# A change to a kernel

A Trainium2 kernel in raw Bass. Each change is traced through the code before it is run; then its result is given, and at the end why.

## The inputs

The reference program's inputs, by name, type and shape:

~~~text
x: float32 [1250, 1024]
src: int32 [20000]
dst: int32 [20000]
L0_gnn_W: float32 [1024, 1024]
L0_gnn_a: float32 [1, 2048]
L0_mix_w_query_left: float32 [1024, 1024]
L0_mix_w_query_right: float32 [1024, 1024]
L0_mix_w_key: float32 [1024, 1024]
L0_mix_w_value: float32 [1024, 1024]
L0_ffn_gate_W: float32 [1024, 8]
L0_ffn_gate_b: float32 [8]
L0_ffn_expert_W: float32 [8, 1024, 1024]
L0_ffn_expert_b: float32 [8, 1024]
~~~

## The kernel

This version passes the check below. Parts that the changes do not touch are left out, as marked.

~~~python
from contextlib import ExitStack
import concourse.bass as bass
from concourse import mybir
def gps_layer(nc, x, src, dst, gnn_W, gnn_a, w_ql, w_qr, w_key, w_value, gate_W, gate_b, expert_W, expert_b, out):
    f32, f32r = mybir.dt.float32, mybir.dt.float32r
    f16, i32, i16 = mybir.dt.float16, mybir.dt.int32, mybir.dt.int16
    ALU, ACT, AX = mybir.AluOpType, mybir.ActivationFunctionType, mybir.AxisListType
    P = 128
    N, D = x.shape
    E = src.shape[0]
    NE = expert_b.shape[0]
    NT = (N + P - 1) // P
    KB = D // P
    HALF = 512
    NH = D // HALF
    MB = HALF // P
    ROWS = [min(P, N - t * P) for t in range(NT)]
    EP = 125
    EC = E // EP
    assert EP * EC == E
    NB = 7
    CK = 4
    GE = CK * P
    NG = (E + NT * GE) // GE
    NG += NG % 2
    NC = NG * CK
    NW = (N + 3) // 4 * 4
    NEG_SLOPE, GNN_EPS, LN_EPS, GATE_EPS, W_THRES, TOPK = 0.1, 1e-5, 1e-5, 1e-4, 0.1, 2
    NBLK = (TOPK * N + NE * P) // P
    NSLOT = NBLK + 1
    AT_ONCE = 3
    F32_MAX = 3.4028234e38
    SCOLS = [(c, min(HALF, NW - c)) for c in range(0, NW, HALF)]
    base = (nc.sbuf_base + 31) // 32 * 32
    RING, BIG, ACC, RAW, QT, SMALL = 0, 16384, 36864, 47104, 49152, 52224
    ctx = ExitStack()
    with ctx:
        def at(name, word, shape, dt=f32):
            return nc.alloc_sbuf_tensor_at(name, shape, dt, offset=base + 4 * word)
        small_at = [SMALL]
        def small(name, shape, dt=f32):
            words = 1
            for s in shape[1:]:
                words *= s
            t = at(name, small_at[0], shape, dt)
            small_at[0] += (words + 7) // 8 * 8
            assert base + 4 * small_at[0] <= nc.sbuf_usable_end
            return t
        def sem(name):
            return ctx.enter_context(nc.semaphore(name))
# ... lines 51 to 56 left out
        UPPER = [sum(KB - i for i in range(m)) * P for m in range(KB)]
        NUP = UPPER[-1] + P
        LOWER = {}
# ... lines 60 to 62 left out
        NLOW = len(LOWER) * P
# ... lines 64 to 105 left out
        HS = 8
        hot_r = at("hot_r", QT, [P, HS, P], f16)
        hot_c = at("hot_c", QT + 512, [P, HS, 2, NC], f16)
        QE = QT + 512 + HS * NC
# ... lines 110 to 120 left out
        x_in = at("x_in", QT, [P, 2, D])
# ... lines 122 to 131 left out
        EX = BIG + 3 * KB * D
# ... lines 133 to 135 left out
        y = at("y", EX + 3 * D, [P, D])
        bias = at("bias", EX + 4 * D, [P, 2, D])
        assert EX + 6 * D <= RAW
        EARLY = (SMALL - RAW) // D
        x2 = [at(f"x2_{t}", RAW + t * D if t < EARLY else RING + (t - EARLY) * D, [P, D]) for t in range(NT)]
        y_lower = [at(f"y_lower{t}", RING + (NT - EARLY + t) * D, [P, D]) for t in range(NT)]
        y_higher = [at(f"y_higher{t}", BIG + t * D, [P, D]) for t in range(NT)]
        G = RAW
        def gate(name, shape, dt=f32):
            nonlocal G
            words = 1
            for d in shape[1:]:
                words *= d
            t = at(name, G, shape, dt)
            G += (words + 7) // 8 * 8
            assert G <= SMALL
            return t
        g_p = gate("g_p", [P, NT, NE])
        g_key = gate("g_key", [P, NT, NE])
# ... lines 155 to 163 left out
        g_t = gate("g_t", [P, NT])
# ... lines 165 to 174 left out
        tok = gate("tok", [P, NT])
        valid = gate("valid", [P, NT])
        tokv = gate("tokv", [P, NT])
        tri2 = gate("tri2", [P, P])
        io16 = gate("io16", [P, P], f16)
        tok_r = gate("tok_r", [P, 2 * NT, P], f16)
        tok_c = gate("tok_c", [P, 2 * NT, NSLOT], f16)
        ident = small("ident", [P, P])
        ones = small("ones", [P, P])
        stats = small("stats", [P, 2, 6])
        mvx = small("mvx", [P, 2, 2])
# ... lines 186 to 195 left out
        d_tab = small("d_tab", [P, NC], f16)
        g_first = small("g_first", [P, NT + 1], i32)
        gb = small("gb", [P, NE])
        w12 = small("w12", [P, 2, NT])
        pos12 = small("pos12", [P, 2, NT], i32)
        bounds = small("bounds", [P, NE + 1], i32)
        tok_of = small("tok_of", [P, NSLOT], i32)
        tok_now = small("tok_now", [P, 1], i32)
        hexp = small("hexp", [P, 1])
        rank = small("rank", [P, NE])
        ps = ctx.enter_context(nc.psum_tensor("ps", [P, 8, HALF], f32))
        kv_d = nc.dram_tensor("kv_d", (D, D), f32).ap()
        mix_d = nc.dram_tensor("mix_d", (N, D), f32).ap()
        x2_d = nc.dram_tensor("x2_d", (N, D), f32).ap()
        xn2_d = nc.dram_tensor("xn2_d", (N, D), f32).ap()
        y_d = nc.dram_tensor("y_d", ((NBLK + 1) * P, D), f32).ap()
        def half(w, h):
            return w.rearrange("(k p) n -> p k n", p=P)[:, :, h * HALF:(h + 1) * HALF]
        CH = [half(w_value, 0), half(w_key, 0), half(w_key, 1), half(w_value, 1), half(w_key, 0), half(w_key, 1),
              half(w_ql, 0), half(w_qr, 0), half(w_ql, 1), half(w_qr, 1), half(kv_d, 0), half(kv_d, 1),
              half(gnn_W, 0), half(gnn_W, 1)]
        C_KV, C_W, C_EXP = 10, 12, 14
        UNITS = 4
        owner, first = [], {}
        def phase(name, owners):
            first[name] = len(owner)
            owner.extend(owners)
        G_PIECES = []
# ... lines 224 to 230 left out
        LOW_KEYS = list(LOWER)
        LOW_BANKS = [LOW_KEYS[i:i + 4] for i in range(0, len(LOW_KEYS), 4)]
# ... lines 233 to 254 left out
        def released(n):
            return (s_free_act if owner[n] == "act" else s_free_dve), owner[:n + 1].count(owner[n])
        def qt_job(t, i):
            return first["QTMIX"] + (0 if t == 0 else 4 * t - 2) + i
        def mix_job(t, h):
            return first["QTMIX"] + (4 + 4 * t if t < NT - 1 else 4 * NT - 2) + h
# ... lines 261 to 279 left out
        s_x2s = [sem(f"s_x2s{i}") for i in range(2)]
        s_var, s_sd = sem("s_var"), sem("s_sd")
        s_xn2d = [sem(f"s_xn2d{i}") for i in range(2)]
        s_gate_used, s_gate, s_gexp = sem("s_gate_used"), sem("s_gate"), sem("s_gexp")
        s_tri2, s_gtot, s_gtotp, s_toks, s_tokp, s_route = (sem(n) for n in (
            "s_tri2", "s_gtot", "s_gtotp", "s_toks", "s_tokp", "s_route"))
        s_er = [sem(f"s_er{k}") for k in range(KB)]
        s_w12 = sem("s_w12")
        s_bias = [sem(f"s_bias{i}") for i in range(2)]
        s_ehi, s_elo = sem("s_ehi"), sem("s_elo")
        s_gx, s_tok, s_tok_in, s_tr, s_lhi, s_llo, s_mm, s_ye, s_ys, s_rest = (sem(n) for n in (
            "s_gx", "s_tok", "s_tok_in", "s_tr", "s_lhi", "s_llo", "s_mm", "s_ye", "s_ys", "s_rest"))
        s_x2r, s_fin, s_finw = sem("s_x2r"), sem("s_fin"), sem("s_finw")
        s_y12 = [[sem(f"s_y12_{c}_{t}") for t in range(NT)] for c in range(2)]
        s_out = sem("s_out")
        s_chain = sem("s_chain")
        s_pool = sem("s_pool")
        block = ctx.enter_context(nc.Block())
# ... lines 298 to 303 left out
        GNN_END = gnn_job[NT - 1] + 3
        def place_chunks(phase_no, m):
            i, total = phase_no * KB + m - MB, 2 * NH * KB - MB
            if i < 0:
                return range(0)
            return range(EC * i // total, EC * (i + 1) // total)
        @block.sync
        def _(sp):
            def load_unit(u):
                c, r = divmod(u, UNITS)
                if u >= 2:
                    sp.wait_ge(s_wlo, u - 1)
                sp.dma_start(w_raw[:, u % 2], CH[c][:, 2 * r:2 * r + 2, :]).then_inc(s_raw[u % 2], 16)
# ... lines 317 to 356 left out
            for t in range(NT + 1):
                if t < NT:
                    if t >= 2:
                        sp.wait_ge(s_x2s[t % 2], 16 * (t // 2))
                    sp.dma_start(mix_in[0:ROWS[t], t % 2, :], mix_d[t * P:t * P + ROWS[t], :]).then_inc(s_mx[t % 2], 16)
                    sp.dma_start(x_in[0:ROWS[t], t % 2, :], x[t * P:t * P + ROWS[t], :]).then_inc(s_mx[t % 2], 16)
                if t == 0:
                    sp.wait_ge(s_full, first["H1"] + NT)
                    sp.dma_start(gw[:, :, :], gate_W.rearrange("(k p) e -> p k e", p=P)).then_inc(s_gw, 16)
                    sp.dma_start(gb[:, :], gate_b.rearrange("(o e) -> o e", o=1).partition_broadcast(P)).then_inc(s_gw, 16)
                if t >= 1:
                    i = t - 1
                    sp.wait_ge(s_xn2, NT + i + 1)
                    sp.dma_start(xn2_d[i * P:i * P + ROWS[i], :], xn2[0:ROWS[i], i % 2, :]).then_inc(s_xn2d[i % 2], 16)
                    sp.dma_start(x2_d[i * P:i * P + ROWS[i], :], x_in[0:ROWS[i], i % 2, :]).then_inc(s_x2s[i % 2], 16)
            def load_expert(e, running=None):
                for k in range(KB):
                    if running is not None and k == AT_ONCE:
                        sp.wait_ge(s_gx, first_block[running] * 16 + 32)
                    if e >= 1:
                        sp.wait_ge(s_elo, KB * (e - 1) + k + 1)
                    sp.dma_start(e_raw[k][:, :], expert_W[e, k * P:(k + 1) * P, :]).then_inc(s_er[k], 16)
            def load_x2(tiles):
                for t in tiles:
                    sp.dma_start(x2[t][0:ROWS[t], :], x2_d[t * P:t * P + ROWS[t], :]).then_inc(s_x2r, 16)
            def load_bias(e):
                sp.dma_start(bias[:, e % 2, :], expert_b[e:e + 1, :].partition_broadcast(P)).then_inc(s_bias[e % 2], 16)
            sp.wait_ge(s_x2, NT)
            sp.wait_ge(s_full, GNN_END)
            load_expert(0)
            load_bias(0)
            load_bias(1)
            load_expert(1)
            sp.sem_inc(s_ys, 16)
            sp.wait_ge(s_route, 1)
            first_block = [sp.value_load(bounds[0:1, e:e + 1], min_val=0, max_val=NBLK) for e in range(NE + 1)]
            for e in range(NE):
                if e + 2 < NE:
                    load_expert(e + 2, running=e)
                if 1 <= e < NE - 1:
                    load_bias(e + 1)
                if e == NE - 1:
                    sp.wait_ge(s_rest, (NBLK + 1) * 16)
                with sp.Fori(first_block[e], first_block[e + 1]) as i:
                    sp.wait_ge(s_ye, i * 2 + 4)
                    sp.dma_start(y_d[bass.ds(i * P, P), :], y[:, :]).then_inc(s_ys, 16)
                    if e < NE - 1:
                        sp.sem_inc(s_rest, 16)
                if e == 2:
                    for i in range(2):
                        sp.wait_ge(s_xn2d[i], 16 * (NT // 2))
                    with sp.Fori(first_block[NE - 1], NBLK + 1) as i:
                        sp.dma_start(y_d[bass.ds(i * P, P), :], xn2_d[0:P, :]).then_inc(s_rest, 16)
                if e == NE - 3:
                    sp.wait_ge(s_w12, 1)
                    for i in range(2):
                        sp.wait_ge(s_x2s[i], 16 * (NT // 2))
                    load_x2(range(EARLY))
                if e == NE - 2:
                    load_x2(range(EARLY, NT))
            for t in range(NT):
                sp.wait_ge(s_finw, t + 1)
                sp.dma_start(out[t * P:t * P + ROWS[t], :], x2[t][0:ROWS[t], :]).then_inc(s_out, 16)
            sp.wait_ge(s_out, 16 * NT)
        @block.gpsimd
        def _(pool):
            nc.gpsimd.memset(ident[:, :], 0.0).then_inc(s_pool, 1)
            nc.gpsimd.memset(ones[:, :], 1.0).then_inc(s_const, 1)
            pool.wait_ge(s_pool, 1)
            nc.gpsimd.affine_select(out=ident[:, :], in_=ident[:, :], compare_op=ALU.not_equal, fill=1.0,
                                    base=0, pattern=[[-1, P]], channel_multiplier=1).then_inc(s_const, 1)
            nc.gpsimd.iota(rank[:, :], [[-1, NE]], base=NE, channel_multiplier=0,
                           allow_small_or_imprecise_dtypes=True).then_inc(s_const, 1)
            nc.gpsimd.memset(tri[:, :], 0.0).then_inc(s_pool, 1)
            pool.wait_ge(s_pool, 2)
            nc.gpsimd.affine_select(out=tri[:, :], in_=tri[:, :], compare_op=ALU.is_ge, fill=1.0,
# ... lines 433 to 484 left out
            for k in range(KB):
                pool.wait_ge(s_ehi, k + 1)
                nc.gpsimd.tensor_tensor(e_lo[0][:, k, :], e_raw[k][:, :], e_hi[0][:, k, :].bitcast(f32),
                                        ALU.subtract).then_inc(s_elo, 1)
            pool.wait_ge(s_route, 1)
            for i in range(2):
                pool.wait_ge(s_xn2d[i], 16 * (NT // 2))
            n_blocks = pool.value_load(bounds[0:1, NE:NE + 1], min_val=NE, max_val=NBLK)
            def gather(i):
                nc.gpsimd.tensor_copy(tok_now[:, :], tok_of[:, bass.ds(i, 1)]).then_inc(s_tok, 1)
                pool.wait_ge(s_tok, i + 1)
                pool.sem_inc(s_tok_in, 1)
                nc.gpsimd.indirect_dma_start(out=gx[:, :], out_offset=None, in_=xn2_d,
                                             in_offset=bass.IndirectOffsetOnAxis(ap=tok_now[:, :], axis=0)).then_inc(s_gx, 16)
            def gather_y(c, rows):
                for t in range(NT):
                    nc.gpsimd.indirect_dma_start(out=rows[t][0:ROWS[t], :], out_offset=None, in_=y_d,
                                                 in_offset=bass.IndirectOffsetOnAxis(ap=pos12[0:ROWS[t], c, t:t + 1], axis=0)
                                                 ).then_inc(s_y12[c][t], 16)
            gather(0)
            with pool.Fori(1, n_blocks + 1) as i:
                pool.wait_ge(s_tr, i * 2)
                gather(i)
            last_expert = pool.value_load(bounds[0:1, NE - 1:NE], min_val=NE - 1, max_val=NBLK - 1)
            pool.wait_ge(s_ys, last_expert * 16 + 16)
            pool.sem_inc(s_tok_in, 1)
            pool.wait_ge(s_mm, last_expert * 3)
            pool.sem_inc(s_tok_in, 1)
            pool.wait_ge(s_rest, (NBLK + 1) * 16)
            gather_y(0, y_lower)
            pool.wait_ge(s_ys, n_blocks * 16 + 16)
            pool.wait_ge(s_mm, n_blocks * 3)
            pool.sem_inc(s_tok_in, 1)
            gather_y(1, y_higher)
        @block.scalar
        def _(act):
            def split_hi(u):
                c, r = divmod(u, UNITS)
                act.wait_ge(s_raw[u % 2], 16 * (u // 2 + 1))
                if u == UNITS:
                    act.wait_ge(s_pos, 1)
                if c >= 2 and r == 0 and c in ring_free:
                    act.wait_ge(s_full, ring_free[c])
                nc.scalar.copy(w_hi[c % 2][:, 2 * r:2 * r + 2, :], w_raw[:, u % 2]).then_inc(s_whi, 1)
            def evac(n, dst_ap, rows=P, cols=HALF):
                act.wait_ge(s_full, n + 1)
                i = nc.scalar.copy(dst_ap, ps[0:rows, n % NB, 0:cols])
                if owner[n] == "act":
                    i.then_inc(s_free_act, 1)
                else:
                    i.then_inc(s_hi, 1)
# ... lines 536 to 654 left out
            def expert_hi(e):
                for k in range(KB):
                    act.wait_ge(s_er[k], 16 * (e + 1))
                    nc.scalar.copy(e_hi[e % 2][:, k, :], e_raw[k][:, :]).then_inc(s_ehi, 1)
            def block_hi(i, g):
                act.wait_ge(s_tr, i * 2 + (g + 1))
                nc.scalar.copy(lt_hi[:, MB * g:MB * g + MB, :],
                               ps[:, 4 + g, :].rearrange("p (b c) -> p b c", c=P)).then_inc(s_lhi, 1)
# ... lines 663 to 681 left out
        def _(dve):
            chained = [0]
            def link(i):
                chained[0] += 1
                i.then_inc(s_chain, 1)
                dve.wait_ge(s_chain, chained[0])
            def split_lo(u):
                c, r = divmod(u, UNITS)
                dve.wait_ge(s_whi, u + 1)
                nc.vector.tensor_tensor(w_lo[c % 2][:, 2 * r:2 * r + 2, :], w_raw[:, u % 2],
                                        w_hi[c % 2][:, 2 * r:2 * r + 2, :].bitcast(f32), ALU.subtract).then_inc(s_wlo, 1)
            hi_count = [0]
            def evac_lo(n, dst_ap, src_ap, hi_ap):
                hi_count[0] += 1
                dve.wait_ge(s_hi, hi_count[0])
                nc.vector.tensor_tensor(dst_ap, src_ap, hi_ap.bitcast(f32), ALU.subtract).then_inc(s_free_dve, 1)
            def norm_stats(t):
                w, v = ROWS[t], mvx[0:ROWS[t], t % 2, :]
                dve.wait_ge(s_x[t], 16)
                for g in range(2):
                    i = nc.vector.bn_stats(stats[0:w, g, :], acc[0:w, t, g * HALF:(g + 1) * HALF])
                link(i)
                link(nc.vector.bn_aggr(v, stats[0:w, :, :].rearrange("p a b -> p (a b)")))
                nc.vector.tensor_copy(mean[0:w, t:t + 1], v[:, 0:1])
                nc.vector.tensor_scalar(v[:, 1:2], v[:, 1:2], LN_EPS, None, ALU.add).then_inc(s_var, 1)
                dve.wait_ge(s_var, t + 1)
            def normalise(t):
                w = ROWS[t]
                dve.wait_ge(s_sd, t + 1)
                link(nc.vector.reciprocal(nt2[0:w, :], sdx[0:w, t % 2:t % 2 + 1]))
                link(nc.vector.scalar_tensor_tensor(nt1[0:w, :], nt2[0:w, :], nt2[0:w, :], mvx[0:w, t % 2, 1:2], ALU.mult, ALU.mult))
                link(nc.vector.tensor_scalar(nt1[0:w, :], nt1[0:w, :], -0.5, 1.5, ALU.mult, ALU.add))
                link(nc.vector.tensor_tensor(rstd[0:w, t:t + 1], nt1[0:w, :], nt2[0:w, :], ALU.mult))
                nc.vector.tensor_scalar(acc[0:w, t, :], acc[0:w, t, :], mean[0:w, t:t + 1], rstd[0:w, t:t + 1],
                                        ALU.subtract, ALU.mult).then_inc(s_xn, 1)
# ... lines 717 to 728 left out
            V = nc.vector
            def gram_lo(i):
                m, lo, w = G_PIECES[i]
                off, n = UPPER[m] + lo - m * P, first["G"] + i
                evac_lo(n, gu_lo[:, off:off + w], ps[:, n % NB, 0:w], gu_hi[:, off:off + w])
# ... lines 734 to 779 left out
            def place_hot(j):
                if j >= HS:
                    dve.wait_ge(s_ph_used, j - HS + 1)
                s = j % HS
                V.tensor_scalar(hot_r[e_, s, :], iota16[e_, 0:P], pos_lo[e_, j:j + 1], None, ALU.is_equal)
                for i, v in enumerate((src1, dlo)):
                    last = V.tensor_scalar(hot_c[e_, s, i, :], iota16[e_, :], pos_hi[e_, j:j + 1], v[e_, j:j + 1],
                                           ALU.is_equal, ALU.mult)
                last.then_inc(s_ph, 1)
# ... lines 789 to 840 left out
            def mix_out(t):
                w = ROWS[t]
                for h in range(NH):
                    n = mix_job(t, h)
                    dve.wait_ge(s_full, n + 1)
                    nc.vector.tensor_copy(acc[0:w, t, h * HALF:(h + 1) * HALF], ps[0:w, n % NB, :]).then_inc(s_free_dve, 1)
# ... lines 847 to 875 left out
            def scores(t):
                z = att[:, t % 2]
                if t == 0:
                    dve.wait_ge(s_free_act, released(first["AL"] + len(SCOLS) - 1)[1])
                if t >= 2:
                    dve.wait_ge(s_atthi, t - 1)
                    dve.wait_ge(s_attlo, t - 1)
                    dve.wait_ge(s_sum, t - 1)
                link(nc.vector.tensor_tensor(z, al_bc[:, t * P:(t + 1) * P].unsqueeze(1).to_broadcast([P, NT, P]),
                                             ar[:, :].unsqueeze(2).to_broadcast([P, NT, P]), ALU.add))
                nc.vector.scalar_tensor_tensor(z, z, NEG_SLOPE, z, ALU.mult, ALU.max).then_inc(s_z, 1)
# ... lines 887 to 902 left out
            def weights(t):
                w, z = ROWS[t], att[:, t % 2]
                dve.wait_ge(s_e, t + 1)
                nc.vector.scalar_tensor_tensor(z[:, :, 0:w], z[:, :, 0:w], F32_MAX, cnt[:, :, t * P:t * P + w],
                                               ALU.min, ALU.mult).then_inc(s_att, 1)
# ... lines 908 to 954 left out
            def over_experts(v):
                return v.unsqueeze(2).to_broadcast([P, NT, NE])
            def over_tiles(v):
                return v.unsqueeze(1).to_broadcast([P, NT, NE])
# ... lines 959 to 963 left out
            S = sc[:, :, :]
# ... lines 965 to 968 left out
            def choose(pick, scores):
                link(V.tensor_tensor(g_key[:, :, :], scores, over_experts(g_m[:, :]), ALU.is_ge))
                link(V.tensor_tensor(g_key[:, :, :], g_key[:, :, :], over_tiles(rank[:, :]), ALU.mult))
                link(V.tensor_reduce(g_t[:, :], g_key[:, :, :], AX.X, ALU.max))
                link(V.tensor_tensor(pick, g_key[:, :, :], over_experts(g_t[:, :]), ALU.is_equal))
# ... lines 974 to 976 left out
            choose(g_two[:, :, :], g_s2[:, :, :])
            V.tensor_scalar(valid[:, :], tok[:, :], float(N), None, ALU.is_lt)
            link(V.tensor_tensor(g_mask[:, :, :], g_one[:, :, :], g_two[:, :, :], ALU.add))
            V.tensor_tensor(tokv[:, :], tok[:, :], valid[:, :], ALU.mult)
            link(V.tensor_tensor(g_in[:, :, :], g_mask[:, :, :].rearrange("p t e -> p e t"),
                                 valid[:, :].unsqueeze(1).to_broadcast([P, NE, NT]), ALU.mult))
            flat2 = g_in[:, :, :].rearrange("p a b -> p (a b)")
            link(V.tensor_tensor_scan(g_run[:, :, :].rearrange("p a b -> p (a b)"), flat2, flat2, 0.0, ALU.add, ALU.max))
            link(V.memset(g_ends[:, :], 0.0))
            link(V.tensor_copy(g_ends[:, 1:NE + 1], g_run[:, :, NT - 1]))
            V.tensor_tensor(g_tot[:, :], g_ends[:, 1:NE + 1], g_ends[:, 0:NE], ALU.subtract).then_inc(s_gtot, 1)
            dve.wait_ge(s_gtotp, 1)
            link(V.tensor_scalar(g_nbi[:, :], ps[:, 7, NE:2 * NE], float(P - 1), None, ALU.add))
# ... lines 990 to 1011 left out
            for c in range(2):
                C2 = slice(c * NT, (c + 1) * NT)
                V.tensor_tensor(tok_r[:, C2, :], io16[:, :].unsqueeze(1).to_broadcast([P, NT, P]),
                                p_lo[:, c, :].unsqueeze(2).to_broadcast([P, NT, P]), ALU.is_equal)
                link(V.tensor_tensor(tok_c[:, C2, :], io16[:, 0:NSLOT].unsqueeze(1).to_broadcast([P, NT, NSLOT]),
                                     p_hi[:, c, :].unsqueeze(2).to_broadcast([P, NT, NSLOT]), ALU.is_equal))
                V.tensor_tensor(tok_c[:, C2, :], tok_c[:, C2, :], tokv[:, :].unsqueeze(2).to_broadcast([P, NT, NSLOT]),
                                ALU.mult).then_inc(s_toks, 1)
            dve.wait_ge(s_tokp, 1)
            V.tensor_copy(tok_of[:, :], ps[:, 7, 0:NSLOT]).then_inc(s_route, 1)
            dve.sem_inc(s_ye, 2)
            def expert_lo(e):
                for k in range(KB):
                    dve.wait_ge(s_ehi, KB * e + k + 1)
                    V.tensor_tensor(e_lo[e % 2][:, k, :], e_raw[k][:, :], e_hi[e % 2][:, k, :].bitcast(f32),
                                    ALU.subtract).then_inc(s_elo, 1)
            def block_lo(i, g):
                dve.wait_ge(s_lhi, i * 2 + (g + 1))
                V.tensor_tensor(lt_lo[:, MB * g:MB * g + MB, :], ps[:, 4 + g, :].rearrange("p (b c) -> p b c", c=P),
                                lt_hi[:, MB * g:MB * g + MB, :].bitcast(f32), ALU.subtract).then_inc(s_llo, 1)
            for g in range(2):
                block_lo(0, g)
            dve.wait_ge(s_gexp, 1)
            link(V.tensor_reduce(g_t[:, :], g_p[:, :, :], AX.X, ALU.add))
            link(V.reciprocal(g_t[:, :], g_t[:, :]))
            link(V.tensor_tensor(g_p[:, :, :], g_p[:, :, :], over_experts(g_t[:, :]), ALU.mult))
            link(V.tensor_scalar(g_p[:, :, :], g_p[:, :, :], W_THRES, None, ALU.max))
            for c, pick in enumerate((g_one, g_two)):
                link(V.tensor_tensor(g_key[:, :, :], g_p[:, :, :], pick[:, :, :], ALU.mult))
                link(V.tensor_reduce(w12[:, c, :], g_key[:, :, :], AX.X, ALU.add))
            link(V.tensor_tensor(g_t[:, :], w12[:, 0, :], w12[:, 1, :], ALU.add))
            link(V.reciprocal(g_t[:, :], g_t[:, :]))
            link(V.tensor_scalar(g_t[:, :], g_t[:, :], 1.0 / TOPK, None, ALU.mult))
            V.tensor_tensor(w12[:, :, :], w12[:, :, :], g_t[:, :].unsqueeze(1).to_broadcast([P, 2, NT]), ALU.mult).then_inc(s_w12, 1)
            first_block = [dve.value_load(bounds[0:1, e:e + 1], min_val=0, max_val=NBLK) for e in range(NE + 1)]
            for e in range(NE):
                if e + 1 < NE:
                    expert_lo(e + 1)
                dve.wait_ge(s_bias[e % 2], 16 * (e // 2 + 1))
                with dve.Fori(first_block[e], first_block[e + 1]) as i:
                    block_lo(i + 1, 0)
                    dve.wait_ge(s_ys, i * 16 + 16)
                    for h in range(NH):
                        c = slice(h * HALF, (h + 1) * HALF)
                        dve.wait_ge(s_mm, i * 3 + (2 + h))
                        V.tensor_tensor(y[:, c], ps[:, h, :], bias[:, e % 2, c], ALU.add).then_inc(s_ye, 1)
                    block_lo(i + 1, 1)
            dve.wait_ge(s_x2r, 16 * NT)
            for t in range(NT):
                v = x2[t][0:ROWS[t], :]
                dve.wait_ge(s_y12[0][t], 16)
                V.scalar_tensor_tensor(v, y_lower[t][0:ROWS[t], :], w12[0:ROWS[t], 0, t:t + 1], v, ALU.mult, ALU.add).then_inc(s_fin, 1)
            for t in range(NT):
                v = x2[t][0:ROWS[t], :]
                dve.wait_ge(s_fin, t + 1)
                dve.wait_ge(s_y12[1][t], 16)
                V.scalar_tensor_tensor(v, y_higher[t][0:ROWS[t], :], w12[0:ROWS[t], 1, t:t + 1], v, ALU.mult, ALU.add).then_inc(s_finw, 1)
        @block.tensor
        def _(pe):
            def bank_free(n):
                if n >= NB:
                    pe.wait_ge(*released(n - NB))
            def chunk_ready(c):
                pe.wait_ge(s_wlo, UNITS * (c + 1))
            def three(o, lh, ll, rh, rl, k, last_k):
                nc.tensor.matmul(o, lh, rh, start=(k == 0), stop=False)
                nc.tensor.matmul(o, lh, rl, start=False, stop=False)
                return nc.tensor.matmul(o, ll, rh, start=False, stop=(k == last_k))
            def gram_piece(i, t):
                m, lo, w = G_PIECES[i]
                r = ROWS[t]
                a, b = (v[0:r, t, m * P:(m + 1) * P] for v in (xn_hi, xn_lo))
                c, d = (v[0:r, t, lo:lo + w] for v in (xn_hi, xn_lo))
                last = three(ps[:, i % NB, 0:w], a, b, c, d, t, NT - 1)
                if t == NT - 1:
                    last.then_inc(s_full, 1)
# ... lines 1088 to 1108 left out
            def place_edges(j):
                pe.wait_ge(s_ph, j + 1)
                if j == 0:
                    pe.wait_ge(s_pos, 1)
                s = j % HS
                nc.tensor.matmul(ps[:, 7, 0:2 * NC], hot_r[0:EP, s, :], hot_c[0:EP, s, :, :].rearrange("p a b -> p (a b)"),
                                 start=(j == 0), stop=(j == EC - 1)).then_inc(s_ph_used, 1)
            def gram(k, m, part):
                if k <= m:
                    off = UPPER[k] + (m - k) * P
                    return (gu_hi, gu_lo)[part][:, off:off + P]
                off = LOWER[(k, m)]
                return (gl_hi, gl_lo)[part][:, off:off + P]
# ... lines 1122 to 1150 left out
            def transposes(n, tile, g, w):
                for b in range(MB):
                    last = nc.tensor.transpose(ps[:, n % NB, b * P:b * P + w], tile[0:w, (MB * g + b) * P:(MB * g + b + 1) * P],
                                               ident[0:w, 0:w])
                last.then_inc(s_full, 1)
# ... lines 1156 to 1161 left out
            def nodes_times_chunk(c, name, start_job):
                for t in range(NT):
                    n, w = start_job + t, ROWS[t]
                    bank_free(n)
                    for k in range(KB):
                        if t == 0 and k % 2 == 0:
                            pe.wait_ge(s_wlo, UNITS * c + k // 2 + 1)
                        last = three(ps[0:w, n % NB, :], xt_hi[:, k, t * P:t * P + w], xt_lo[:, k, t * P:t * P + w],
                                     w_hi[c % 2][:, k, :], w_lo[c % 2][:, k, :], k, KB - 1)
                    last.then_inc(s_full, 1)
# ... lines 1172 to 1175 left out
            def q_transposes(t):
                pe.wait_ge(*released(first["QR1"] + t))
                for g in range(2):
                    n = qt_job(t, g)
                    bank_free(n)
                    transposes(n, acc[:, t, :], g, ROWS[t])
# ... lines 1182 to 1274 left out
            def block_transposes(g):
                for b in range(MB):
                    k = MB * g + b
                    last = nc.tensor.transpose(ps[:, 4 + g, b * P:(b + 1) * P], gx[:, k * P:(k + 1) * P], ident[:, :])
                last.then_inc(s_tr, 1)
            pe.wait_ge(s_route, 1)
            first_block = [pe.value_load(bounds[0:1, e:e + 1], min_val=0, max_val=NBLK) for e in range(NE + 1)]
            pe.wait_ge(s_gx, 16)
            for g in range(2):
                block_transposes(g)
            for e in range(NE):
                pe.wait_ge(s_elo, KB * (e + 1))
                with pe.Fori(first_block[e], first_block[e + 1]) as i:
                    for g in range(2):
                        pe.wait_ge(s_llo, i * 2 + (g + 1))
                        for h in range(NH):
                            c = slice(h * HALF, (h + 1) * HALF)
                            if g == 0:
                                pe.wait_ge(s_ye, i * 2 + (1 + h))
                            for k in range(MB * g, MB * g + MB):
                                last = three(ps[:, h, :], lt_hi[:, k, :], lt_lo[:, k, :], e_hi[e % 2][:, k, c], e_lo[e % 2][:, k, c],
                                             k, KB - 1)
                            if g == 1 or h == 1:
                                last.then_inc(s_mm, 1)
                        if g == 0:
                            pe.wait_ge(s_gx, i * 16 + 32)
                        block_transposes(g)
_INS = ["x", "src", "dst", "L0_gnn_W", "L0_gnn_a", "L0_mix_w_query_left", "L0_mix_w_query_right", "L0_mix_w_key",
        "L0_mix_w_value", "L0_ffn_gate_W", "L0_ffn_gate_b", "L0_ffn_expert_W", "L0_ffn_expert_b"]
def kernel(**inputs):
    import numpy as np
    import concourse.bacc as bacc
    from concourse.bass_utils import run_bass_kernel_spmd
    nc = bacc.Bacc("TRN2", target_bir_lowering=False, num_devices=1)
    arrays, args = {}, []
    for name in _INS:
        a = np.ascontiguousarray(inputs[name])
        arrays["in_" + name] = a
        args.append(nc.dram_tensor("in_" + name, a.shape, mybir.dt.from_np(a.dtype), kind="ExternalInput").ap())
    y = nc.dram_tensor("out_0", inputs["x"].shape, mybir.dt.float32, kind="ExternalOutput").ap()
    gps_layer(nc, *args, y)
    r = run_bass_kernel_spmd(nc, [arrays], core_ids=[0])
    return r.results[0]["out_0"]
~~~

## The check

Each version is built for the chip and then run in the instruction-level simulator with its race detector on. The run must end, and the outputs must be finite and agree with the reference within bounds. A version can fail by a data race, a semaphore race, a deadlock, NaN or inf, wrong values, a read of memory that it has not written, or a refusal by the build. The simulator fills memory that was never written with NaN and refuses most reads of bytes that still belong to an earlier tile. The race detector takes semaphore waits and drains, with what follows from them, as order. Queue order serves between TensorE's matmuls and transposes, except in the row-tile case below; on another engine it does not order a compute instruction's write after an earlier compute instruction's read, whatever the distance. It also counts as data races, when nothing orders them, two engines on one PSUM bank and 32-partition quadrant, reads included; two matmuls from different row tiles of one tiling mode into one bank and quadrant; and two Pool instructions in which different Q7 cores both read or both write the same 16 partitions, the cores being counted from each operand's start partition. A wait on an engine's compute instruction covers its earlier compute instructions. Most reads of SBUF or PSUM bytes last written under another tensor's name are refused, padding included.

## Change 1, to the kernel above

~~~diff
--- before.py
+++ after.py
@@ -3,7 +3,7 @@
 from concourse import mybir
 def gps_layer(nc, x, src, dst, gnn_W, gnn_a, w_ql, w_qr, w_key, w_value, gate_W, gate_b, expert_W, expert_b, out):
     f32, f32r = mybir.dt.float32, mybir.dt.float32r
-    f16, i32, i16 = mybir.dt.float16, mybir.dt.int32, mybir.dt.int16
+    f16, bf16, i32, i16 = mybir.dt.float16, mybir.dt.bfloat16, mybir.dt.int32, mybir.dt.int16
     ALU, ACT, AX = mybir.AluOpType, mybir.ActivationFunctionType, mybir.AxisListType
     P = 128
     N, D = x.shape
@@ -42,6 +42,8 @@
             words = 1
             for s in shape[1:]:
                 words *= s
+            if dt == f16:
+                words = (words + 1) // 2
             t = at(name, small_at[0], shape, dt)
             small_at[0] += (words + 7) // 8 * 8
             assert base + 4 * small_at[0] <= nc.sbuf_usable_end
@@ -136,19 +138,18 @@
         y = at("y", EX + 3 * D, [P, D])
         bias = at("bias", EX + 4 * D, [P, 2, D])
         assert EX + 6 * D <= RAW
-        EARLY = (SMALL - RAW) // D
-        x2 = [at(f"x2_{t}", RAW + t * D if t < EARLY else RING + (t - EARLY) * D, [P, D]) for t in range(NT)]
-        y_lower = [at(f"y_lower{t}", RING + (NT - EARLY + t) * D, [P, D]) for t in range(NT)]
-        y_higher = [at(f"y_higher{t}", BIG + t * D, [P, D]) for t in range(NT)]
+        res = at("res", SMALL - D, [P, D])
         G = RAW
         def gate(name, shape, dt=f32):
             nonlocal G
             words = 1
             for d in shape[1:]:
                 words *= d
+            if dt in (f16, bf16):
+                words = (words + 1) // 2
             t = at(name, G, shape, dt)
             G += (words + 7) // 8 * 8
-            assert G <= SMALL
+            assert G <= SMALL - D
             return t
         g_p = gate("g_p", [P, NT, NE])
         g_key = gate("g_key", [P, NT, NE])
@@ -179,6 +180,12 @@
         io16 = gate("io16", [P, P], f16)
         tok_r = gate("tok_r", [P, 2 * NT, P], f16)
         tok_c = gate("tok_c", [P, 2 * NT, NSLOT], f16)
+        tok_s = gate("tok_s", [P, 2 * NT, NSLOT], bf16)
+        tok_w = gate("tok_w", [P, 2 * NT, 3, NSLOT], bf16)
+        w_part = gate("w_part", [P, 3, 2 * NT], bf16)
+        w_rest = gate("w_rest", [P, 2 * NT])
+        slot_f = gate("slot_f", [P, NSLOT])
+        slot_e = gate("slot_e", [P, NSLOT])
         ident = small("ident", [P, P])
         ones = small("ones", [P, P])
         stats = small("stats", [P, 2, 6])
@@ -196,19 +203,20 @@
         d_tab = small("d_tab", [P, NC], f16)
         g_first = small("g_first", [P, NT + 1], i32)
         gb = small("gb", [P, NE])
-        w12 = small("w12", [P, 2, NT])
+        w12 = small("w12", [P, 2 * NT])
         pos12 = small("pos12", [P, 2, NT], i32)
         bounds = small("bounds", [P, NE + 1], i32)
         tok_of = small("tok_of", [P, NSLOT], i32)
+        row_of = small("row_of", [P, NSLOT], i32)
+        w_slot = small("w_slot", [P, NSLOT])
         tok_now = small("tok_now", [P, 1], i32)
+        row_now = small("row_now", [P, 1], i32)
         hexp = small("hexp", [P, 1])
         rank = small("rank", [P, NE])
         ps = ctx.enter_context(nc.psum_tensor("ps", [P, 8, HALF], f32))
         kv_d = nc.dram_tensor("kv_d", (D, D), f32).ap()
         mix_d = nc.dram_tensor("mix_d", (N, D), f32).ap()
-        x2_d = nc.dram_tensor("x2_d", (N, D), f32).ap()
         xn2_d = nc.dram_tensor("xn2_d", (N, D), f32).ap()
-        y_d = nc.dram_tensor("y_d", ((NBLK + 1) * P, D), f32).ap()
         def half(w, h):
             return w.rearrange("(k p) n -> p k n", p=P)[:, :, h * HALF:(h + 1) * HALF]
         CH = [half(w_value, 0), half(w_key, 0), half(w_key, 1), half(w_value, 1), half(w_key, 0), half(w_key, 1),
@@ -284,14 +292,13 @@
         s_tri2, s_gtot, s_gtotp, s_toks, s_tokp, s_route = (sem(n) for n in (
             "s_tri2", "s_gtot", "s_gtotp", "s_toks", "s_tokp", "s_route"))
         s_er = [sem(f"s_er{k}") for k in range(KB)]
-        s_w12 = sem("s_w12")
+        s_wtab, s_wsum, s_wslot = sem("s_wtab"), sem("s_wsum"), sem("s_wslot")
         s_bias = [sem(f"s_bias{i}") for i in range(2)]
         s_ehi, s_elo = sem("s_ehi"), sem("s_elo")
-        s_gx, s_tok, s_tok_in, s_tr, s_lhi, s_llo, s_mm, s_ye, s_ys, s_rest = (sem(n) for n in (
-            "s_gx", "s_tok", "s_tok_in", "s_tr", "s_lhi", "s_llo", "s_mm", "s_ye", "s_ys", "s_rest"))
-        s_x2r, s_fin, s_finw = sem("s_x2r"), sem("s_fin"), sem("s_finw")
-        s_y12 = [[sem(f"s_y12_{c}_{t}") for t in range(NT)] for c in range(2)]
-        s_out = sem("s_out")
+        s_gx, s_tok, s_tr, s_lhi, s_llo, s_mm, s_ye = (sem(n) for n in (
+            "s_gx", "s_tok", "s_tr", "s_lhi", "s_llo", "s_mm", "s_ye"))
+        s_passed = sem("s_passed")
+        s_row, s_res, s_sum2, s_sc = sem("s_row"), sem("s_res"), sem("s_sum2"), sem("s_sc")
         s_chain = sem("s_chain")
         s_pool = sem("s_pool")
         block = ctx.enter_context(nc.Block())
@@ -368,7 +375,7 @@
                     i = t - 1
                     sp.wait_ge(s_xn2, NT + i + 1)
                     sp.dma_start(xn2_d[i * P:i * P + ROWS[i], :], xn2[0:ROWS[i], i % 2, :]).then_inc(s_xn2d[i % 2], 16)
-                    sp.dma_start(x2_d[i * P:i * P + ROWS[i], :], x_in[0:ROWS[i], i % 2, :]).then_inc(s_x2s[i % 2], 16)
+                    sp.dma_start(out[i * P:i * P + ROWS[i], :], x_in[0:ROWS[i], i % 2, :]).then_inc(s_x2s[i % 2], 16)
             def load_expert(e, running=None):
                 for k in range(KB):
                     if running is not None and k == AT_ONCE:
@@ -376,9 +383,6 @@
                     if e >= 1:
                         sp.wait_ge(s_elo, KB * (e - 1) + k + 1)
                     sp.dma_start(e_raw[k][:, :], expert_W[e, k * P:(k + 1) * P, :]).then_inc(s_er[k], 16)
-            def load_x2(tiles):
-                for t in tiles:
-                    sp.dma_start(x2[t][0:ROWS[t], :], x2_d[t * P:t * P + ROWS[t], :]).then_inc(s_x2r, 16)
             def load_bias(e):
                 sp.dma_start(bias[:, e % 2, :], expert_b[e:e + 1, :].partition_broadcast(P)).then_inc(s_bias[e % 2], 16)
             sp.wait_ge(s_x2, NT)
@@ -387,37 +391,18 @@
             load_bias(0)
             load_bias(1)
             load_expert(1)
-            sp.sem_inc(s_ys, 16)
             sp.wait_ge(s_route, 1)
             first_block = [sp.value_load(bounds[0:1, e:e + 1], min_val=0, max_val=NBLK) for e in range(NE + 1)]
-            for e in range(NE):
+            for e in range(NE - 1):
                 if e + 2 < NE:
                     load_expert(e + 2, running=e)
-                if 1 <= e < NE - 1:
+                if e >= 1:
+                    sp.wait_ge(s_ye, first_block[e] * 2 + 2)
                     load_bias(e + 1)
-                if e == NE - 1:
-                    sp.wait_ge(s_rest, (NBLK + 1) * 16)
-                with sp.Fori(first_block[e], first_block[e + 1]) as i:
-                    sp.wait_ge(s_ye, i * 2 + 4)
-                    sp.dma_start(y_d[bass.ds(i * P, P), :], y[:, :]).then_inc(s_ys, 16)
-                    if e < NE - 1:
-                        sp.sem_inc(s_rest, 16)
-                if e == 2:
-                    for i in range(2):
-                        sp.wait_ge(s_xn2d[i], 16 * (NT // 2))
-                    with sp.Fori(first_block[NE - 1], NBLK + 1) as i:
-                        sp.dma_start(y_d[bass.ds(i * P, P), :], xn2_d[0:P, :]).then_inc(s_rest, 16)
-                if e == NE - 3:
-                    sp.wait_ge(s_w12, 1)
-                    for i in range(2):
-                        sp.wait_ge(s_x2s[i], 16 * (NT // 2))
-                    load_x2(range(EARLY))
-                if e == NE - 2:
-                    load_x2(range(EARLY, NT))
-            for t in range(NT):
-                sp.wait_ge(s_finw, t + 1)
-                sp.dma_start(out[t * P:t * P + ROWS[t], :], x2[t][0:ROWS[t], :]).then_inc(s_out, 16)
-            sp.wait_ge(s_out, 16 * NT)
+            sp.wait_ge(s_sc, first_block[NE] * 16 + 16)
+            sp.sem_inc(s_passed, 1)
+            for i in range(2):
+                sp.wait_ge(s_x2s[i], 16 * (NT // 2))
         @block.gpsimd
         def _(pool):
             nc.gpsimd.memset(ident[:, :], 0.0).then_inc(s_pool, 1)
@@ -489,33 +474,35 @@
             pool.wait_ge(s_route, 1)
             for i in range(2):
                 pool.wait_ge(s_xn2d[i], 16 * (NT // 2))
-            n_blocks = pool.value_load(bounds[0:1, NE:NE + 1], min_val=NE, max_val=NBLK)
+            first_block = [pool.value_load(bounds[0:1, e:e + 1], min_val=0, max_val=NBLK) for e in range(NE + 1)]
             def gather(i):
                 nc.gpsimd.tensor_copy(tok_now[:, :], tok_of[:, bass.ds(i, 1)]).then_inc(s_tok, 1)
                 pool.wait_ge(s_tok, i + 1)
-                pool.sem_inc(s_tok_in, 1)
+                pool.sem_inc(s_passed, 1)
                 nc.gpsimd.indirect_dma_start(out=gx[:, :], out_offset=None, in_=xn2_d,
                                              in_offset=bass.IndirectOffsetOnAxis(ap=tok_now[:, :], axis=0)).then_inc(s_gx, 16)
-            def gather_y(c, rows):
-                for t in range(NT):
-                    nc.gpsimd.indirect_dma_start(out=rows[t][0:ROWS[t], :], out_offset=None, in_=y_d,
-                                                 in_offset=bass.IndirectOffsetOnAxis(ap=pos12[0:ROWS[t], c, t:t + 1], axis=0)
-                                                 ).then_inc(s_y12[c][t], 16)
             gather(0)
-            with pool.Fori(1, n_blocks + 1) as i:
-                pool.wait_ge(s_tr, i * 2)
-                gather(i)
-            last_expert = pool.value_load(bounds[0:1, NE - 1:NE], min_val=NE - 1, max_val=NBLK - 1)
-            pool.wait_ge(s_ys, last_expert * 16 + 16)
-            pool.sem_inc(s_tok_in, 1)
-            pool.wait_ge(s_mm, last_expert * 3)
-            pool.sem_inc(s_tok_in, 1)
-            pool.wait_ge(s_rest, (NBLK + 1) * 16)
-            gather_y(0, y_lower)
-            pool.wait_ge(s_ys, n_blocks * 16 + 16)
-            pool.wait_ge(s_mm, n_blocks * 3)
-            pool.sem_inc(s_tok_in, 1)
-            gather_y(1, y_higher)
+            pool.wait_ge(s_wslot, 1)
+            nc.gpsimd.memset(res[:, :], 0.0).then_inc(s_pool, 1)
+            pool.wait_ge(s_pool, 5)
+            pool.sem_inc(s_sc, 16)
+            for e in range(NE):
+                pool.wait_ge(s_sc, first_block[e] * 16 + 16)
+                pool.sem_inc(s_passed, 1)
+                with pool.Fori(first_block[e], first_block[e + 1]) as i:
+                    nc.gpsimd.tensor_copy(row_now[:, :], row_of[:, bass.ds(i, 1)]).then_inc(s_row, 1)
+                    pool.wait_ge(s_row, i + 1)
+                    pool.sem_inc(s_passed, 1)
+                    nc.gpsimd.indirect_dma_start(out=res[:, :], out_offset=None, in_=out,
+                                                 in_offset=bass.IndirectOffsetOnAxis(ap=row_now[:, :], axis=0),
+                                                 bounds_check=N - 1, oob_is_err=False).then_inc(s_res, 16)
+                    pool.wait_ge(s_tr, i * 2 + 2)
+                    gather(i + 1)
+                    pool.wait_ge(s_sum2, i + 1)
+                    pool.sem_inc(s_passed, 1)
+                    nc.gpsimd.indirect_dma_start(out=out, out_offset=bass.IndirectOffsetOnAxis(ap=row_now[:, :], axis=0),
+                                                 in_=y[:, :], in_offset=None,
+                                                 bounds_check=N - 1, oob_is_err=False).then_inc(s_sc, 16)
         @block.scalar
         def _(act):
             def split_hi(u):
@@ -977,7 +964,7 @@
             choose(g_two[:, :, :], g_s2[:, :, :])
             V.tensor_scalar(valid[:, :], tok[:, :], float(N), None, ALU.is_lt)
             link(V.tensor_tensor(g_mask[:, :, :], g_one[:, :, :], g_two[:, :, :], ALU.add))
-            V.tensor_tensor(tokv[:, :], tok[:, :], valid[:, :], ALU.mult)
+            V.scalar_tensor_tensor(tokv[:, :], tok[:, :], 1.0, valid[:, :], ALU.add, ALU.mult)
             link(V.tensor_tensor(g_in[:, :, :], g_mask[:, :, :].rearrange("p t e -> p e t"),
                                  valid[:, :].unsqueeze(1).to_broadcast([P, NE, NT]), ALU.mult))
             flat2 = g_in[:, :, :].rearrange("p a b -> p (a b)")
@@ -1013,12 +1000,13 @@
                 C2 = slice(c * NT, (c + 1) * NT)
                 V.tensor_tensor(tok_r[:, C2, :], io16[:, :].unsqueeze(1).to_broadcast([P, NT, P]),
                                 p_lo[:, c, :].unsqueeze(2).to_broadcast([P, NT, P]), ALU.is_equal)
-                link(V.tensor_tensor(tok_c[:, C2, :], io16[:, 0:NSLOT].unsqueeze(1).to_broadcast([P, NT, NSLOT]),
+                link(V.tensor_tensor(tok_s[:, C2, :], io16[:, 0:NSLOT].unsqueeze(1).to_broadcast([P, NT, NSLOT]),
                                      p_hi[:, c, :].unsqueeze(2).to_broadcast([P, NT, NSLOT]), ALU.is_equal))
-                V.tensor_tensor(tok_c[:, C2, :], tok_c[:, C2, :], tokv[:, :].unsqueeze(2).to_broadcast([P, NT, NSLOT]),
+                V.tensor_tensor(tok_c[:, C2, :], tok_s[:, C2, :], tokv[:, :].unsqueeze(2).to_broadcast([P, NT, NSLOT]),
                                 ALU.mult).then_inc(s_toks, 1)
             dve.wait_ge(s_tokp, 1)
-            V.tensor_copy(tok_of[:, :], ps[:, 7, 0:NSLOT]).then_inc(s_route, 1)
+            link(V.tensor_scalar(slot_f[:, :], ps[:, 7, 0:NSLOT], -1.0, None, ALU.add))
+            V.tensor_scalar(tok_of[:, :], slot_f[:, :], 0.0, None, ALU.max).then_inc(s_route, 1)
             dve.sem_inc(s_ye, 2)
             def expert_lo(e):
                 for k in range(KB):
@@ -1029,8 +1017,6 @@
                 dve.wait_ge(s_lhi, i * 2 + (g + 1))
                 V.tensor_tensor(lt_lo[:, MB * g:MB * g + MB, :], ps[:, 4 + g, :].rearrange("p (b c) -> p b c", c=P),
                                 lt_hi[:, MB * g:MB * g + MB, :].bitcast(f32), ALU.subtract).then_inc(s_llo, 1)
-            for g in range(2):
-                block_lo(0, g)
             dve.wait_ge(s_gexp, 1)
             link(V.tensor_reduce(g_t[:, :], g_p[:, :, :], AX.X, ALU.add))
             link(V.reciprocal(g_t[:, :], g_t[:, :]))
@@ -1038,11 +1024,28 @@
             link(V.tensor_scalar(g_p[:, :, :], g_p[:, :, :], W_THRES, None, ALU.max))
             for c, pick in enumerate((g_one, g_two)):
                 link(V.tensor_tensor(g_key[:, :, :], g_p[:, :, :], pick[:, :, :], ALU.mult))
-                link(V.tensor_reduce(w12[:, c, :], g_key[:, :, :], AX.X, ALU.add))
-            link(V.tensor_tensor(g_t[:, :], w12[:, 0, :], w12[:, 1, :], ALU.add))
+                link(V.tensor_reduce(w12[:, c * NT:(c + 1) * NT], g_key[:, :, :], AX.X, ALU.add))
+            link(V.tensor_tensor(g_t[:, :], w12[:, 0:NT], w12[:, NT:2 * NT], ALU.add))
             link(V.reciprocal(g_t[:, :], g_t[:, :]))
             link(V.tensor_scalar(g_t[:, :], g_t[:, :], 1.0 / TOPK, None, ALU.mult))
-            V.tensor_tensor(w12[:, :, :], w12[:, :, :], g_t[:, :].unsqueeze(1).to_broadcast([P, 2, NT]), ALU.mult).then_inc(s_w12, 1)
+            for c in range(2):
+                last = V.tensor_tensor(w12[:, c * NT:(c + 1) * NT], w12[:, c * NT:(c + 1) * NT], g_t[:, :], ALU.mult)
+            link(last)
+            link(V.tensor_copy(w_part[:, 0, :], w12[:, :]))
+            link(V.tensor_tensor(w_rest[:, :], w12[:, :], w_part[:, 0, :], ALU.subtract))
+            link(V.tensor_copy(w_part[:, 1, :], w_rest[:, :]))
+            link(V.tensor_tensor(w_rest[:, :], w_rest[:, :], w_part[:, 1, :], ALU.subtract))
+            link(V.tensor_copy(w_part[:, 2, :], w_rest[:, :]))
+            for j in range(3):
+                last = V.tensor_tensor(tok_w[:, :, j, :], tok_s[:, :, :],
+                                       w_part[:, j, :].unsqueeze(2).to_broadcast([P, 2 * NT, NSLOT]), ALU.mult)
+            last.then_inc(s_wtab, 1)
+            V.tensor_scalar(slot_e[:, :], slot_f[:, :], 0.0, 8192.0, ALU.is_lt, ALU.mult)
+            for g in range(2):
+                block_lo(0, g)
+            dve.wait_ge(s_wsum, 1)
+            V.tensor_tensor(row_of[:, :], slot_f[:, :], slot_e[:, :], ALU.add)
+            V.tensor_reduce(w_slot[:, :], ps[:, 7, 0:3 * NSLOT].rearrange("p (j s) -> p s j", j=3), AX.X, ALU.add).then_inc(s_wslot, 1)
             first_block = [dve.value_load(bounds[0:1, e:e + 1], min_val=0, max_val=NBLK) for e in range(NE + 1)]
             for e in range(NE):
                 if e + 1 < NE:
@@ -1050,22 +1053,16 @@
                 dve.wait_ge(s_bias[e % 2], 16 * (e // 2 + 1))
                 with dve.Fori(first_block[e], first_block[e + 1]) as i:
                     block_lo(i + 1, 0)
-                    dve.wait_ge(s_ys, i * 16 + 16)
+                    dve.wait_ge(s_sc, i * 16 + 16)
                     for h in range(NH):
                         c = slice(h * HALF, (h + 1) * HALF)
                         dve.wait_ge(s_mm, i * 3 + (2 + h))
                         V.tensor_tensor(y[:, c], ps[:, h, :], bias[:, e % 2, c], ALU.add).then_inc(s_ye, 1)
                     block_lo(i + 1, 1)
-            dve.wait_ge(s_x2r, 16 * NT)
-            for t in range(NT):
-                v = x2[t][0:ROWS[t], :]
-                dve.wait_ge(s_y12[0][t], 16)
-                V.scalar_tensor_tensor(v, y_lower[t][0:ROWS[t], :], w12[0:ROWS[t], 0, t:t + 1], v, ALU.mult, ALU.add).then_inc(s_fin, 1)
-            for t in range(NT):
-                v = x2[t][0:ROWS[t], :]
-                dve.wait_ge(s_fin, t + 1)
-                dve.wait_ge(s_y12[1][t], 16)
-                V.scalar_tensor_tensor(v, y_higher[t][0:ROWS[t], :], w12[0:ROWS[t], 1, t:t + 1], v, ALU.mult, ALU.add).then_inc(s_finw, 1)
+                    dve.wait_ge(s_res, i * 16 + 16)
+                    dve.wait_ge(s_ye, i * 2 + 4)
+                    V.scalar_tensor_tensor(y[:, :], y[:, :], w_slot[:, bass.ds(i, 1)], res[:, :],
+                                           ALU.mult, ALU.add).then_inc(s_sum2, 1)
         @block.tensor
         def _(pe):
             def bank_free(n):
@@ -1282,6 +1279,11 @@
             pe.wait_ge(s_gx, 16)
             for g in range(2):
                 block_transposes(g)
+            pe.wait_ge(s_wtab, 1)
+            for c in range(2 * NT):
+                last = nc.tensor.matmul(ps[:, 7, 0:3 * NSLOT], tok_r[:, c, :], tok_w[:, c, :, :].rearrange("p a b -> p (a b)"),
+                                        start=(c == 0), stop=(c == 2 * NT - 1))
+            last.then_inc(s_wsum, 1)
             for e in range(NE):
                 pe.wait_ge(s_elo, KB * (e + 1))
                 with pe.Fori(first_block[e], first_block[e + 1]) as i:
@@ -1298,7 +1300,9 @@
                                 last.then_inc(s_mm, 1)
                         if g == 0:
                             pe.wait_ge(s_gx, i * 16 + 32)
-                        block_transposes(g)
+                            pe.wait_ge(s_llo, i * 2 + 2)
+                            for b in range(2):
+                                block_transposes(b)
 _INS = ["x", "src", "dst", "L0_gnn_W", "L0_gnn_a", "L0_mix_w_query_left", "L0_mix_w_query_right", "L0_mix_w_key",
         "L0_mix_w_value", "L0_ffn_gate_W", "L0_ffn_gate_b", "L0_ffn_expert_W", "L0_ffn_expert_b"]
 def kernel(**inputs):
~~~

### Trace

1. The hunks in diff order.
- `bf16` is added, and `small` and `gate` now halve the words of 2-byte types.
- `x2`, `y_lower` and `y_higher` go. `res` sits at `SMALL - D`, and gate tables must end at `SMALL - D`.
- `tok_s`, `tok_w`, `w_part`, `w_rest`, `slot_f`, `slot_e`, `row_of`, `w_slot` and `row_now` are new. `w12` is flattened. `x2_d` and `y_d` go.
- Semaphores: `s_wtab`, `s_wsum`, `s_wslot`, `s_passed`, `s_row`, `s_res`, `s_sum2` and `s_sc` come in. `s_ys`, `s_rest`, `s_w12`, `s_x2r`, `s_fin`, `s_finw`, `s_y12`, `s_out` and `s_tok_in` go.
- SP stores `x_in` straight to `out`, and its block stores and final stores go. `load_bias` gains a wait on `s_ye`.
- Pool, per block: copy `row_now`, gather `res` from `out`, gather the next `gx`, scatter `y` to `out`.
- DVE: tokens are stored plus 1, three bf16 weight tables are built, and each block ends with a multiply-add into `y`.
- PE: weight matmuls into bank 7; both transposes of block i+1 now stand before the g=1 matmuls of block i, where formerly only the first did.

2. Space. `acc` fills `ACC` to `RAW`, 10240 words, which suggests NT = 10 at D = 1024. `x_in` is 49152..51200 and `res` is 51200..52224, so they do not overlap. The gate total cannot be formed, because several gate lines are left out; the `assert` guards it.

3. Token codes. A valid slot gives `slot_f` = token, an empty one gives -1. `tok_of` is max(-1, 0) = 0, a legal row for the `xn2_d` gather. `row_of` is -1 + 8192 = 8191 for an empty slot, above `N - 1`, so `bounds_check` with `oob_is_err=False` skips it. The memset of `res` covers rows that a gather skips. No token repeats inside one expert, so the repeated-destination warning of the Trainium skill's DMA page is not met. Values close.

4. Weight parts. Three bf16 pieces carry about 24 bits. `tok_r` is f16 with 0/1 and `tok_w` is bf16, both 2-byte. Among the valid tokens each slot has at most one contributor. `start` is set only at c = 0, and `3 * NSLOT` is near 84 columns, inside one bank. Is bank 7 still being read when PE writes it? DVE reads it for `slot_f` before it signals `s_wtab`, and PE waits `s_wtab`. DVE's reduce of bank 7 waits `s_wsum`. Closed.

5. Startup cycle? Pool does `gather(0)`, then waits `s_wslot`. PE transposes after `s_gx` 16, waits `s_wtab`, and does the weight matmuls. DVE signals `s_wtab` before `block_lo(0, g)`, then waits `s_wsum`. No printed wait closes a cycle. The first `s_pool` increments between the printed ones are left out, so the constant 5 is not countable.

6. Steady state, i = 0. PE's g=0 waits are `s_ye` 1 and 2, met by `dve.sem_inc(s_ye, 2)`. Then come `s_gx` 32 and `s_llo` 2. Pool issues `gather(1)` after `s_tr` 2, which does not depend on block 0's sum. DVE waits `s_sc` 16, given by `sem_inc(s_sc, 16)`, evacuates on `s_mm` 2 and 3, runs `block_lo(1, 1)`, and waits `s_res` 16 and `s_ye` 4. Then `s_sum2` = 1 and Pool scatters. At i = 1, DVE waits `s_sc` 32 before rewriting `y`. At a middle block i = 5, PE needs `s_gx` 112, supplied by `gather(6)`, which is issued before scatter 5. The last block issues `gather(n_blocks)`, slot at most NBLK, inside NSLOT. No deadlock found.

7. Banks 4 and 5. The new `s_llo, i * 2 + 2` wait precedes both transposes, so DVE's and ACT's reads of block i are finished. Closed for PSUM.

8. What of `lt_hi[4:8]`? PE's g=1 matmuls of block i read it after the transposes of block i+1 have signalled `s_tr` 2i+4. `block_hi(i + 1, 1)` waits only for that value inside the helper, then writes `lt_hi[4:8]`. Formerly the second transpose followed the g=1 matmuls, so its `s_tr` covered them. The caller, ACT's expert loop, is left out and may wait on `s_mm`: the increment at g=0, h=1 (count 3i+1) has no printed waiter that needs it exactly. This stays open. For `lt_lo[4:8]` DVE has already waited `s_mm` 3i+3, so that side is closed.

9. Are x2 stores complete before Pool gathers from `out`? In the printed lines Pool waits `s_xn2d`, not `s_x2s`; the old SP wait preceding `load_x2` is gone. The Trainium skill's DMA page says that placing DMAs on one queue does not order their completion, and the last `out` store is issued after the last `xn2_d` store, so `s_xn2d` does not show it complete. SP's own `s_x2s` waits reach only 64 of 80 in the loop. However, the old gate tables already ran over `x_in` (`tok_r` alone took 2560 words from past `RAW`, and `QT` is only 2048 past it). Some DVE wait on those stores may therefore stand in left-out lines ahead of `s_route`. Unresolved by print.

10. `tok_now` life. `gather(i+1)` rewrites it after `s_tr` 2i+2; PE's transposes waited for the full `s_gx` of gather i, so that DMA had finished with its offsets. Closed.

11. `row_now` life. At block i Pool runs `tensor_copy(row_now, row_of[i])`, waits `s_row` i+1, and issues the `res` gather. After `s_sum2` i+1 it issues the scatter, with `out_offset=bass.IndirectOffsetOnAxis(ap=row_now[:, :], axis=0)` and `.then_inc(s_sc, 16)`. What stands between that scatter and the next `tensor_copy` into `row_now`? Inside one expert the next Pool instruction is that copy. The `s_sc` wait is written before `with pool.Fori(...)`, once per expert.

12. Real numbers for step 11: expert 0 with blocks 0, 1 and 2. Before the loop `s_sc` ≥ 16 is met by the seed. Block 0's scatter will bring it to 32. Block 1's copy is issued with no wait for 32; the last wait passed was `s_sum2` 1, which precedes the scatter. DVE waits `s_sc` 32, but Pool receives that only through `s_sum2` 2, after the copy. So the scatter's read of `row_now` and the copy's write are unordered. The check takes semaphore waits and drains, with what follows from them, as order, and none stands between these two. About 2N/NE tokens per expert is more than 128 for a plausible NE, so some expert has two blocks.

13. Does the gather's earlier read of `row_now` differ? It is covered: `s_sum2` follows DVE's `s_res` wait. Only the scatter is exposed. Within the same expert the gather of `out` at block 1 also overlaps scatter 0 in flight. Their rows differ, so that is a hazard only if the whole tensor is counted.

14. Weighing. The `row_now` overwrite is visible in printed lines and occurs at the first expert with two blocks. The `lt_hi` overwrite (possible, caller unseen) and the `out` read without `s_x2s` (possible) are of the same kind. Values, PSUM and waits otherwise close. The forecast is a data race, with the chance of a pass left for an offset read that is counted as finished at issue.

Verdict before the run: it fails with a data race (chance of passing: 30 in 100).

### Result

The version failed with a data race.

~~~text
RaceCondition: Single-core race (core 0)
READ(slot_e_168) without proper synchronization with prior op WRITE(slot_e_168) which is DVE instruction #1481, but this READ is only synchronized with DVE instructions through #1480.
Prior Instruction I-5171 : DVE TensorScalarPtr out=[dt.float32@slot_e_168_set:[[28, 128], [1, 28]]] in=[dt.float32@slot_f_167_set:[[28, 128], [1, 28]], 0, 8192] op0=AluOpType.is_lt reverse0=False op1=AluOpType.mult reverse1=False apply_transpose=False is_tensor_scalar_addr=False is_scalar_tensor_tensor=False is_tensor_tensor_scan=False negate_second_output=False 
Current Instruction I-5177 : DVE TensorTensor wait:S[s_wsum]>=1 out=[dt.int32@row_of_190_set:[[28, 128], [1, 28]]] in=[dt.float32@slot_f_167_set:[[28, 128], [1, 28]], dt.float32@slot_e_168_set:[[28, 128], [1, 28]]] op=AluOpType.add 
~~~

## Trying a fix

Both operations are DVE's. Prior, #1481, is the `tensor_scalar` that writes `slot_e`; current is the `tensor_tensor` that reads it into `row_of`. The wait for `s_wsum` reaches back through PE's wait on `s_wtab` only to the last `tok_w` product, #1480. `slot_e` is written just after that product, carries no increment, and the two `block_lo(0, g)` calls supply no wait on it. The change added this write without `link`. The repair must make DVE wait for it; `link` does so at the producer and leaves `s_wtab` alone. The same kind of gap stands in step 11: inside one expert, nothing orders Pool's copy into `row_now` after the previous scatter's read of it. Moving the `s_sc` wait inside the loop, at `i * 16 + 16`, supplies that scatter's completion.

~~~diff
--- before.py
+++ after.py
@@ -488,7 +488,7 @@
             pool.sem_inc(s_sc, 16)
             for e in range(NE):
-                pool.wait_ge(s_sc, first_block[e] * 16 + 16)
-                pool.sem_inc(s_passed, 1)
                 with pool.Fori(first_block[e], first_block[e + 1]) as i:
+                    pool.wait_ge(s_sc, i * 16 + 16)
+                    pool.sem_inc(s_passed, 1)
                     nc.gpsimd.tensor_copy(row_now[:, :], row_of[:, bass.ds(i, 1)]).then_inc(s_row, 1)
                     pool.wait_ge(s_row, i + 1)
@@ -1041,5 +1041,5 @@
                                        w_part[:, j, :].unsqueeze(2).to_broadcast([P, 2 * NT, NSLOT]), ALU.mult)
             last.then_inc(s_wtab, 1)
-            V.tensor_scalar(slot_e[:, :], slot_f[:, :], 0.0, 8192.0, ALU.is_lt, ALU.mult)
+            link(V.tensor_scalar(slot_e[:, :], slot_f[:, :], 0.0, 8192.0, ALU.is_lt, ALU.mult))
             for g in range(2):
                 block_lo(0, g)
~~~

DVE now waits for `slot_e` before the sum. Pool waits for scatter i-1, already issued, before it reuses `row_now`; block 0 is met by the seed of 16, so no cycle arises and the counts hold. Later `s_sc` increments follow the wait. The main risk is step 8: unless left-out ACT lines wait on `s_mm`, `lt_hi[4:8]` is overwritten too early. The spare count 3i+1 makes such a wait likely. Chance of passing: 68 in 100.

The patched version stopped with an error in the simulator.

~~~text
RuntimeError: Attempt to update semaphore #199 s_sc in software dma but it must start at 0 and instead its value is 16
~~~

### A second try, on top of the first

The `slot_e` race is gone, and another fault that it hid now shows. Number 199 is the semaphore `s_sc`; 16 is its value at its first update by a software DMA, where 0 is demanded. `pool.sem_inc(s_sc, 16)` seeds it before the first scatter from `y` to `out` carries `.then_inc(s_sc, 16)`. The Trainium skill's DMA page likewise asks that a DMA's semaphore be 0 at first use. The change set this off: the former seeded `s_ys` was raised by SP's DMAs, whereas these scatters go through Pool. This repair drops the seed and subtracts 16 from all three waits: Pool's and DVE's at block i become `i * 16`, SP's final one `first_block[NE] * 16`. The seed's place after the `s_pool` wait goes to an increment of `s_passed`, which no DMA raises and no printed line waits for.

~~~diff
--- before.py
+++ after.py
@@ -400,5 +400,5 @@
                     sp.wait_ge(s_ye, first_block[e] * 2 + 2)
                     load_bias(e + 1)
-            sp.wait_ge(s_sc, first_block[NE] * 16 + 16)
+            sp.wait_ge(s_sc, first_block[NE] * 16)
             sp.sem_inc(s_passed, 1)
             for i in range(2):
@@ -486,8 +486,8 @@
             nc.gpsimd.memset(res[:, :], 0.0).then_inc(s_pool, 1)
             pool.wait_ge(s_pool, 5)
-            pool.sem_inc(s_sc, 16)
+            pool.sem_inc(s_passed, 1)
             for e in range(NE):
                 with pool.Fori(first_block[e], first_block[e + 1]) as i:
-                    pool.wait_ge(s_sc, i * 16 + 16)
+                    pool.wait_ge(s_sc, i * 16)
                     pool.sem_inc(s_passed, 1)
                     nc.gpsimd.tensor_copy(row_now[:, :], row_of[:, bass.ds(i, 1)]).then_inc(s_row, 1)
@@ -1054,5 +1054,5 @@
                 with dve.Fori(first_block[e], first_block[e + 1]) as i:
                     block_lo(i + 1, 0)
-                    dve.wait_ge(s_sc, i * 16 + 16)
+                    dve.wait_ge(s_sc, i * 16)
                     for h in range(NH):
                         c = slice(h * HALF, (h + 1) * HALF)
~~~

Only scatters now raise `s_sc`, from 0; block i waits for the i scatters before it, and SP for all. DVE's first reads of `res` and `w_slot` stay ordered through `s_res`, whose gather follows Pool's `s_wslot` and `s_pool` waits. The stopped run had already passed `block_hi(1, 1)` and the first gather from `out` with no race reported, which weakens steps 8 and 9. Later blocks and the output values are still untested. Chance of passing: 79 in 100.

The patched version passed the check.

The run confirms that the patched version meets the check, though it was not run on a chip. `link` and the unseeded `s_sc` cure the two reported faults. Moving Pool's wait inside the loop was never tested alone, so its need is not proven; it gives up the overlap of one scatter with the next gather of `res` inside an expert. The first try's word on ACT's wait was a guess at left-out lines, and the spare count 3i+1 does not support it: a wait at that count would not cover the g=1 matmuls, which read `lt_hi[4:8]` after it.

## Why change 1 failed

The check's own rule decides the first fault: semaphore waits and drains, with what follows from them, are order, and DVE queue order alone did not serve. Before the change there was no `slot_e` to protect.

The second rule is the simulator's: the semaphore of a software DMA must start at 0. The former seed sat on a semaphore that SP's DMAs raised.

On a chip the Trainium skill says the drain does not make a same-engine read after write safe, but it also measured that one intervening DVE op removes the staleness. Here two `block_lo` subtractions intervene, so harm is not shown; whether a chip would suffer was not run.

The trace in hindsight. The forecast named the right kind of failure but not the cause reported: steps 11, 12 and 14 blame Pool's overwrite of `row_now`. Step 3 closed too early with "Values close.", never asking what orders the `slot_e` write before the `row_of` add. Step 5 traced `s_wtab` and `s_wsum` without noting that the write lies between them. Steps 6 and 12 took the seed of `s_sc` as harmless and did not ask whether a software DMA may start from 16. Step 14's sum that values, PSUM and waits otherwise close is therefore false.

The patched version ran with no race reported over the doubts of steps 8 and 9, which rested on left-out lines; what protects those places is not printed. It does not settle the `row_now` overwrite, because the wait moved into the loop was not tested alone.

To carry over. When a change adds writes on DVE, check each one that has no `link` or increment against its next reader: a cross-engine wait between them covers only what was issued up to the increment it traces back to. When a software DMA raises a semaphore, check also that nothing seeds it first.
